# A change to a kernel

A Trainium2 kernel in raw Bass. Each change is traced through the code before it is run; then its result is given, and at the end why.

## The inputs

From the reference program:

~~~python
kernel_name = 'mk_seq_preln_d1_jaxref_r8_96ab4f'
~~~

The reference program's inputs, by name, type and shape:

~~~text
L0_attn_x: float32 [1, 2048, 128]
L0_attn_Wq: float32 [128, 128]
L0_attn_bq: float32 [128]
L0_attn_Wk: float32 [128, 128]
L0_attn_bk: float32 [128]
L0_attn_Wv: float32 [128, 128]
L0_attn_bv: float32 [128]
L0_attn_Wo: float32 [128, 128]
L0_attn_bo: float32 [128]
L0_ffn_w_gate: float32 [352, 128]
L0_ffn_w_up: float32 [352, 128]
L0_ffn_w_down: float32 [128, 352]
~~~

## The kernel

This version passes the check below. Lines that stand in the diff are not repeated here, as marked.

~~~python
import concourse.bass as bass
from concourse import mybir
from contextlib import ExitStack
def preln_attention_fp4_ffn_kernel(nc, x, Wq, bq, Wk, bk, Wv, bv, Wo, bo, w_gate, w_up, w_down, out):
    fp32, fp16 = mybir.dt.float32, mybir.dt.float16
    ALU, ACT, AX = mybir.AluOpType, mybir.ActivationFunctionType, mybir.AxisListType
    P = 128
    S, D = x.shape[1], x.shape[2]
    NT = S // P
    INNER = w_gate.shape[0]
    BLOCK = 16
    WROWS = 88
    WT = INNER // WROWS
    QC = D + INNER
# ... lines 15 to 21 stand in the diff
    x_rows = x[0, :, :].rearrange("(p i) d -> p i d", i=NT)
    out_rows = out[0, :, :].rearrange("(p i) d -> p i d", i=NT)
    ctx = ExitStack()
    with ctx:
        def sb(name, shape, dt=fp32):
            return ctx.enter_context(nc.sbuf_tensor(name, shape, dt))
        def sem(name):
            return ctx.enter_context(nc.semaphore(name))
        x_sb = sb("x_sb", [P, NT, D])
        xbo = sb("xbo", [P, NT, D])
        w_in = sb("w_in", [P, 4, D])
        bias_col = sb("bias_col", [P, 3])
        bo_rows = sb("bo_rows", [P, D])
        ident = sb("ident", [P, P])
        minus_half = sb("minus_half", [P, NT])
        stats1 = sb("stats1", [P, NT, 6])
        mv1 = sb("mv1", [P, NT, 2])
        rstd1 = sb("rstd1", [P, NT])
        xnT_hi = sb("xnT_hi", [P, S], fp16)
        xnT_lo = sb("xnT_lo", [P, S], fp16)
        wT_hi = sb("wT_hi", [P, 3, D], fp16)
        wT_lo = sb("wT_lo", [P, 3, D], fp16)
        woT = sb("woT", [P, D])
        kT_hi = sb("kT_hi", [P, S], fp16)
        kT_lo = sb("kT_lo", [P, S], fp16)
        qT_hi = sb("qT_hi", [P, S], fp16)
        qT_lo = sb("qT_lo", [P, S], fp16)
        vo = sb("vo", [P, NT, D])
        wgu_in = sb("wgu_in", [WROWS, 2 * WT, D])
        wd_in = sb("wd_in", [P, INNER])
        wgu_q = sb("wgu_q", [WROWS, 2 * WT, D])
        wgu_a = sb("wgu_a", [WROWS, 2 * WT, D])
        wd_q = sb("wd_q", [P, INNER])
        wd_a = sb("wd_a", [P, INNER])
        wgu_s = sb("wgu_s", [WROWS, 3, 2 * WT * D // BLOCK])
        wd_s = sb("wd_s", [P, 3, INNER // BLOCK])
        wguT = sb("wguT", [P, 2, INNER])
        wdT = sb("wdT", [P, 3, P])
        th1 = sb("th1", [P, 2, S])
        th2 = sb("th2", [P, 2, S])
        rl = sb("rl", [P, 2, S])
        rmax = sb("rmax", [P, 2, 2])
        nbias = sb("nbias", [P, 2])
        theta = sb("theta", [P, 2, S])
        prob = sb("prob", [P, 2, S])
        den = sb("den", [P, 2])
        rden = sb("rden", [P, 2])
        probT = sb("probT", [P, 2, S])
        xn = probT[:, 0, :].rearrange("p (i d) -> p i d", d=D)
        vT = prob[:, 1, :]
        x2 = sb("x2", [P, D])
        st2 = sb("st2", [P, 6])
        mv2 = sb("mv2", [P, 2])
        ve2 = sb("ve2", [P, 1])
        rs2 = sb("rs2", [P, 1])
        qsrc = sb("qsrc", [P, QC])
        qsc = sb("qsc", [P, 3, QC // BLOCK])
        qv = sb("qv", [P, QC])
        qa = sb("qa", [P, QC])
        qdst = sb("qdst", [P, 2, BANK])
# ... lines 82 to 88 stand in the diff
        RING = 4
        ps_pv, ps_dn = ps[:, 6, 0:D], ps[:, 7, 0:D]
        ps_gate, ps_up = ps[:, 2, 0:INNER], ps[:, 3, 0:INNER]
        s_xin = [sem(f"s_xin{c}") for c in range(4)]
        s_w = sem("s_w")
        s_bias = sem("s_bias")
# ... lines 95 to 101 stand in the diff
        s_rstd1 = sem("s_rstd1")
        s_xn = sem("s_xn")
        s_xbo = sem("s_xbo")
        s_job = sem("s_job")
        s_up_hi = sem("s_up_hi")
        s_up_lo = sem("s_up_lo")
        s_wq = sem("s_wq")
        s_qk = sem("s_qk")
        s_tanh = sem("s_tanh")
        s_relu = sem("s_relu")
        s_nb = sem("s_nb")
        s_u = sem("s_u")
        s_theta = sem("s_theta")
        s_exp = sem("s_exp")
        s_pt = sem("s_pt")
        s_ptc = sem("s_ptc")
        s_pv = sem("s_pv")
        s_x2 = sem("s_x2")
        s_keep = sem("s_keep")
        s_rden = sem("s_rden")
        s_c = sem("s_c")
        s_ve = sem("s_ve")
        s_rs = sem("s_rs")
        s_q = sem("s_q")
        s_abs = sem("s_abs")
        s_wabs = sem("s_wabs")
        s_xhq = sem("s_xhq")
        s_ft = sem("s_ft")
        s_fc = sem("s_fc")
        s_gate = sem("s_gate")
        s_up = sem("s_up")
        s_tg = sem("s_tg")
        s_ga = sem("s_ga")
        s_h = sem("s_h")
        s_dn = sem("s_dn")
        s_y = sem("s_y")
        block = ctx.enter_context(nc.Block())
        def wait(eng, s, v):
            if not (isinstance(v, int) and v <= 0):
                eng.wait_ge(s, v)
        def tile(t, i):
            return t[:, bass.ds(i, 1), :].rearrange("p a n -> p (a n)")
        def over(t):
            return t.rearrange("p (b a) -> p b a", a=1).broadcast_to([t.shape[0], t.shape[1], BLOCK])
# ... lines 146 to 154 stand in the diff
                body(j, 0, lambda off: True)
                body(j + 1, 1, lambda off: True)
            for j in range(first + 2 * pairs, NT + LAST):
                body(j, j % 2, lambda off, j=j: 0 <= j - off < NT)
        JOB_BANK = [0, 1, 2, 3, 4, 5, 6, 7, 0, 1, 4, 5, 6, 7, 4, 5, 6, 7, 4, 5, 6, 7, 6, 7]
        JOBS = len(JOB_BANK)
        HAS_LO = [n <= 9 or 18 <= n <= 20 for n in range(JOBS)]
        def jobs_of(slot):
            return {0: range(10, 14), 1: range(14, 21), 2: range(21, JOBS)}.get(slot, ())
        X_JOBS = (0, 1, 3, 4)
        X_DONE = (1, 2, 4, 5)
        def projection(n):
            if n < 9:
                return 0, n - 5
            if n == 9:
                return 1, 0
            return (2, n - 10) if n < 14 else (1, n - 17)
        def lo_done(n):
            return sum(HAS_LO[:n + 1])
        @block.sync
        def _(sp):
            for c in range(4):
                sp.dma_start(x_sb[:, 4 * c:4 * c + 4, :], x_rows[:, 4 * c:4 * c + 4, :]).then_inc(s_xin[c], 16)
            for n, b in enumerate((bk, bq, bv)):
                sp.dma_start(bias_col[:, n:n + 1], b.rearrange("(p a) -> p a", a=1)).then_inc(s_bias, 16)
            sp.dma_start(bo_rows[:, :], bo.rearrange("(a n) -> a n", a=1).broadcast_to([P, D])).then_inc(s_bo, 16)
            for a, w in enumerate((w_gate, w_up)):
                sp.dma_start(wgu_in[:, WT * a:WT * a + WT, :],
# ... lines 183 to 194 stand in the diff
            pool.wait_ge(s_zero, 1)
            nc.gpsimd.affine_select(out=ident[:, :], in_=ident[:, :], compare_op=ALU.not_equal, fill=1.0,
                                    base=0, pattern=[[-1, P]], channel_multiplier=1).then_inc(s_ident, 1)
            nc.gpsimd.memset(minus_half[:, :], -0.5)
            nc.gpsimd.memset(qdst[:, :, QC:BANK], 0.0).then_inc(s_zero, 1)
            pool.wait_ge(s_zero, 2)
            for c in range(4):
                pool.wait_ge(s_ln1, 9 * (c + 1))
                nc.gpsimd.tensor_tensor(rstd1[:, 4 * c:4 * c + 4], mv1[:, 4 * c:4 * c + 4, 1],
                                        minus_half[:, 0:4], ALU.pow).then_inc(s_rstd1, 1)
            pool.wait_ge(s_bo, 16)
            for i in range(NT):
                if i % 4 == 0:
                    pool.wait_ge(s_xin[i // 4], 16)
                nc.gpsimd.tensor_tensor(xbo[:, i, :], x_sb[:, i, :], bo_rows[:, :], ALU.add).then_inc(s_xbo, 1)
            def theta_half(j, par, h):
                pool.wait_ge(s_u, 2 * j + h + 1)
                cols = slice(h * HALF, (h + 1) * HALF)
# ... lines 213 to 229 stand in the diff
            slots(pool, body)
        @block.scalar
        def _(act):
            for n, w in enumerate((Wk, Wq, Wv, Wo)):
                act.dma_start(w_in[:, n, :], w).then_inc(s_w, 16)
            act.wait_ge(s_ident, 1)
            nc.scalar.activation(den[:, 0:1], ident[:, 0:1], ACT.Exp)
            def copy_out(n):
                act.wait_ge(s_job, n + 1)
                bank = ps[:, JOB_BANK[n], :]
                if n == 2:
                    nc.scalar.copy(wT_hi[:, :, :], bank[:, 0:3 * D].rearrange("p (w n) -> p w n", w=3))
                    ins = nc.scalar.copy(woT[:, :], bank[:, 3 * D:4 * D])
                elif n < 5:
                    g = X_JOBS.index(n)
                    ins = nc.scalar.copy(xnT_hi[:, g * BANK:(g + 1) * BANK], bank)
                elif n < 14 or 18 <= n <= 20:
                    kind, g = projection(n)
                    dst = (kT_hi, qT_hi, vT)[kind]
                    if n == 5:
                        act.wait_ge(s_bias, 48)
                    ins = nc.scalar.activation(dst[:, g * BANK:(g + 1) * BANK], bank, ACT.Identity,
                                               bias=bias_col[:, kind:kind + 1])
                elif n < 18:
                    g = n - 14
                    ins = nc.scalar.copy(vo[:, 4 * g:4 * g + 4, :], bank.rearrange("p (i n) -> p i n", i=4))
                elif n < 23:
                    ins = nc.scalar.copy(wguT[:, n - 21, :], bank[:, 0:INNER])
                else:
                    nc.scalar.copy(wdT[:, 0:2, :], bank[:, 0:2 * P].rearrange("p (t n) -> p t n", t=2))
                    ins = nc.scalar.copy(wdT[0:INNER - 2 * P, 2, :], bank[0:INNER - 2 * P, 2 * P:3 * P])
# ... lines 261 to 272 stand in the diff
                    wait(act, s_pv, j - 3)
# ... lines 274 to 315 stand in the diff
                        nc.scalar.activation(wgu_a[:, :, :], wgu_q[:, :, :], ACT.Abs, scale=MAGIC).then_inc(s_wabs, 1)
                    if j == 1:
                        act.wait_ge(s_wq, 11)
# ... lines 319 to 324 stand in the diff
            def quantize(src, sc, v, a, steps, base, magnitudes, count):
                amax, scale, inv = sc[:, 0, :], sc[:, 1, :], sc[:, 2, :]
                nc.vector.tensor_reduce(amax, blocks(src), AX.X, ALU.max, apply_absolute_value=True).then_inc(steps, 1)
                yield
                dve.wait_ge(steps, base + 1)
                nc.vector.tensor_scalar(scale, amax, 1.0 / 6.0, 1e-12, ALU.mult, ALU.max).then_inc(steps, 1)
                yield
                dve.wait_ge(steps, base + 2)
                nc.vector.reciprocal(inv, scale).then_inc(steps, 1)
                yield
                dve.wait_ge(steps, base + 3)
                nc.vector.scalar_tensor_tensor(out=blocks(v), in0=blocks(src), scalar=SHRINK, in1=over(inv),
                                               op0=ALU.mult, op1=ALU.mult).then_inc(steps, 1)
                yield
                dve.wait_ge(magnitudes, count)
                nc.vector.scalar_tensor_tensor(out=v, in0=a, scalar=FLOOR * MAGIC, in1=v,
                                               op0=ALU.max, op1=ALU.add).then_inc(steps, 1)
                yield
                dve.wait_ge(steps, base + 5)
                nc.vector.scalar_tensor_tensor(out=v, in0=a, scalar=FLOOR * MAGIC, in1=v,
                                               op0=ALU.max, op1=ALU.subtract, reverse1=True).then_inc(steps, 1)
                yield
            def normalize(c):
                dve.wait_ge(s_rstd1, c + 1)
                for i in range(4 * c, 4 * c + 4):
                    nc.vector.tensor_scalar(xn[:, i, :], x_sb[:, i, :], mv1[:, i, 0:1], rstd1[:, i:i + 1],
                                            ALU.subtract, ALU.mult).then_inc(s_xn, 1)
            for c in range(4):
                dve.wait_ge(s_xin[c], 16)
                for i in range(4 * c, 4 * c + 4):
                    nc.vector.bn_stats(stats1[:, i, :], x_sb[:, i, :]).then_inc(s_ln1, 1)
                for i in range(4 * c, 4 * c + 4):
                    dve.wait_ge(s_ln1, 9 * c + i % 4 + 1)
                    nc.vector.bn_aggr(mv1[:, i, :], stats1[:, i, :]).then_inc(s_ln1, 1)
                dve.wait_ge(s_ln1, 9 * c + 8)
                nc.vector.tensor_scalar(mv1[:, 4 * c:4 * c + 4, 1], mv1[:, 4 * c:4 * c + 4, 1], EPS, None,
                                        ALU.add).then_inc(s_ln1, 1)
                if c > 0:
                    normalize(c - 1)
            normalize(3)
            def remainder(n):
                dve.wait_ge(s_up_hi, n + 1)
                bank = ps[:, JOB_BANK[n], :]
                if n == 2:
                    ins = nc.vector.tensor_tensor(wT_lo[:, :, :], bank[:, 0:3 * D].rearrange("p (w n) -> p w n", w=3),
                                                  wT_hi[:, :, :], ALU.subtract)
                elif n < 5:
                    g = X_JOBS.index(n)
                    cols = slice(g * BANK, (g + 1) * BANK)
                    ins = nc.vector.tensor_tensor(xnT_lo[:, cols], bank, xnT_hi[:, cols], ALU.subtract)
                else:
                    kind, g = projection(n)
                    hi, lo = ((kT_hi, kT_lo), (qT_hi, qT_lo))[kind]
                    cols = slice(g * BANK, (g + 1) * BANK)
                    ins = nc.vector.scalar_tensor_tensor(out=lo[:, cols], in0=bank, scalar=bias_col[:, kind:kind + 1],
                                                         in1=hi[:, cols], op0=ALU.add, op1=ALU.subtract)
                ins.then_inc(s_up_lo, 1)
            for n in range(10):
                remainder(n)
            def rows(t):
                return t[:, :, :].rearrange("p t k -> p (t k)")
            def weights():
                dve.wait_ge(s_wgu, 32)
                dve.wait_ge(s_wd, 16)
                for src, sc, v, a, base, count in ((rows(wgu_in), wgu_s, rows(wgu_q), rows(wgu_a), 0, 1),
                                                   (wd_in[:, :], wd_s, wd_q[:, :], wd_a[:, :], 7, 2)):
                    yield from quantize(src, sc, v, a, s_wq, base, s_wabs, count)
                    dve.wait_ge(s_wq, base + 6)
# ... lines 393 to 418 stand in the diff
                nc.vector.tensor_scalar(tile(xbo, i), x2[:, :], 1.0, None, ALU.mult).then_inc(s_keep, 1)
                nc.vector.bn_stats(st2[:, :], x2[:, :]).then_inc(s_c, 1)
                yield
                dve.wait_ge(s_c, b + 1)
                yield
                nc.vector.bn_aggr(mv2[:, :], st2[:, :]).then_inc(s_c, 1)
                yield
                dve.wait_ge(s_c, b + 2)
                nc.vector.tensor_scalar(ve2[:, :], mv2[:, 1:2], EPS, None, ALU.add).then_inc(s_ve, 1)
                yield
                dve.wait_ge(s_rs, i + 1)
                nc.vector.tensor_scalar(qsrc[:, 0:D], x2[:, :], mv2[:, 0:1], rs2[:, :],
                                        ALU.subtract, ALU.mult).then_inc(s_c, 1)
                yield
            def stage_d(i, par):
                dve.wait_ge(s_tg, i + 1)
                nc.vector.scalar_tensor_tensor(out=ga[:, :], in0=tg[:, par, :], scalar=1.0, in1=ps_gate,
                                               op0=ALU.add, op1=ALU.mult).then_inc(s_ga, 1)
                yield
                dve.wait_ge(s_ga, i + 1)
                dve.wait_ge(s_up, i + 1)
                nc.vector.scalar_tensor_tensor(out=qsrc[:, D:QC], in0=ga[:, :], scalar=0.5, in1=ps_up,
                                               op0=ALU.mult, op1=ALU.mult).then_inc(s_h, 1)
# ... lines 442 to 491 stand in the diff
                    for n in jobs_of(j):
                        if HAS_LO[n]:
                            remainder(n)
            slots(dve, body)
        @block.tensor
        def _(pe):
            def job(n):
                for m in range(n):
                    if JOB_BANK[m] == JOB_BANK[n]:
                        before = m
                if n > 0 and JOB_BANK[n] in JOB_BANK[:n]:
                    pe.wait_ge(s_up_hi, before + 1)
                    if HAS_LO[before]:
                        pe.wait_ge(s_up_lo, lo_done(before))
                bank = ps[:, JOB_BANK[n], :]
                if n == 2:
                    pe.wait_ge(s_w, 64)
                    for w in range(4):
                        ins = nc.tensor.transpose(bank[:, w * D:(w + 1) * D], w_in[:, w, :], ident[:, :])
                elif n < 5:
                    g = X_JOBS.index(n)
                    for i in range(4 * g, 4 * g + 4):
                        pe.wait_ge(s_xn, i + 1)
                        ins = nc.tensor.transpose(bank[:, (i % 4) * P:(i % 4 + 1) * P], xn[:, i, :], ident[:, :])
                elif n < 14 or 18 <= n <= 20:
                    kind, g = projection(n)
                    pe.wait_ge(s_up_lo, max(X_DONE[g], 3))
                    cols = slice(g * BANK, (g + 1) * BANK)
                    for k, (w, xt) in enumerate(((wT_hi, xnT_hi), (wT_lo, xnT_hi), (wT_hi, xnT_lo))):
                        ins = nc.tensor.matmul(bank, w[:, kind, :], xt[:, cols], start=k == 0, stop=k == 2)
                elif n < 18:
                    g = n - 14
                    pe.wait_ge(s_up_hi, 11 + g)
                    for i in range(4 * g, 4 * g + 4):
                        ins = nc.tensor.matmul(bank[:, (i % 4) * D:(i % 4 + 1) * D], vT[:, i * P:(i + 1) * P],
                                               woT[:, :], start=True, stop=True)
                elif n < 23:
                    pe.wait_ge(s_wq, 7)
                    for t in range(WT):
                        ins = nc.tensor.transpose(bank[:, t * WROWS:(t + 1) * WROWS], wgu_q[:, (n - 21) * WT + t, :],
                                                  ident[0:WROWS, 0:WROWS])
                else:
                    pe.wait_ge(s_wq, 14)
                    for t in range(3):
                        m = min(P, INNER - t * P)
                        ins = nc.tensor.transpose(bank[0:m, t * P:(t + 1) * P], wd_q[:, t * P:t * P + m], ident[:, :])
                ins.then_inc(s_job, 1)
            pe.wait_ge(s_ident, 1)
            for n in range(10):
# ... lines 541 to 552 stand in the diff
                        c = slice(b * BANK, (b + 1) * BANK)
# ... lines 554 to 563 stand in the diff
                                              prob[:, par, t * P:(t + 1) * P], ident[:, :])
# ... lines 565 to 633 stand in the diff
_OUTS = [((1, 2048, 128), 'float32')]
def kernel(**inputs):
    import numpy as _np
    import concourse.bacc as _bacc
    from concourse import mybir as _mybir
    from concourse.bass_utils import run_bass_kernel_spmd as _run
    nc = _bacc.Bacc("TRN2", target_bir_lowering=False, num_devices=1)
    arrays, args = {}, []
    for name in _INS:
        a = _np.ascontiguousarray(inputs[name])
        arrays[f"in_{name}_dram"] = a
        args.append(nc.dram_tensor(f"in_{name}_dram", a.shape, _mybir.dt.from_np(a.dtype), kind="ExternalInput").ap())
    for i, (shape, dtype) in enumerate(_OUTS):
        dt = _mybir.dt.from_np(_np.dtype(dtype))
        args.append(nc.dram_tensor(f"out_{i}_dram", shape, dt, kind="ExternalOutput").ap())
    preln_attention_fp4_ffn_kernel(nc, *args)
    r = _run(nc, [arrays], core_ids=[0])
    got = tuple(r.results[0][f"out_{i}_dram"] for i in range(len(_OUTS)))
    return got[0]
~~~

## The check

Each version is built for the chip and then run in the instruction-level simulator with its race detector on. The run must end, and the outputs must be finite and agree with the reference within bounds. A version can fail by a data race, a semaphore race, a deadlock, NaN or inf, wrong values, a read of memory that it has not written, or a refusal by the build. The simulator fills memory that was never written with NaN and refuses most reads of bytes that still belong to an earlier tile. The race detector takes semaphore waits and drains, with what follows from them, as order. Queue order serves between TensorE's matmuls and transposes, except in the row-tile case below; on another engine it does not order a compute instruction's write after an earlier compute instruction's read, whatever the distance. It also counts as data races, when nothing orders them, two engines on one PSUM bank and 32-partition quadrant, reads included; two matmuls from different row tiles of one tiling mode into one bank and quadrant; and two Pool instructions in which different Q7 cores both read or both write the same 16 partitions, the cores being counted from each operand's start partition. A wait on an engine's compute instruction covers its earlier compute instructions. Most reads of SBUF or PSUM bytes last written under another tensor's name are refused, padding included.

## Change 1, to the kernel above

~~~diff
--- before.py
+++ after.py
@@ -15,7 +15,7 @@
     HALF = S // 2
     BANK = 512
     EPS = 1e-5
-    LAST = 7
+    LAST = 8
     SHRINK = 1.0 - 2.0 ** -22
     MAGIC = 2.0 ** 22
     FLOOR = 1.25
@@ -82,7 +82,6 @@
         ffT = sb("ffT", [P, 2, BANK])
         tg = sb("tg", [P, 2, INNER])
         ga = sb("ga", [P, INNER])
-        yo = sb("yo", [P, 2, D])
         ps = ctx.enter_context(nc.psum_tensor("ps", [P, 8, BANK], fp32))
         flat = ps[:, :, :].rearrange("p b n -> p (b n)")
         scores = [flat[:, 0:HALF], flat[:, HALF:S]]
@@ -95,7 +94,7 @@
         s_bo = sem("s_bo")
         s_wgu = sem("s_wgu")
         s_wd = sem("s_wd")
-        s_store = [sem(f"s_store{n}") for n in range(2)]
+        s_store = sem("s_store")
         s_zero = sem("s_zero")
         s_ident = sem("s_ident")
         s_ln1 = sem("s_ln1")
@@ -146,9 +145,9 @@
         def blocks(t):
             return t.rearrange("p (b e) -> p b e", e=BLOCK)
         def quant_cols(live):
-            return slice(0 if live(3) else D, QC if live(5) else D)
+            return slice(0 if live(4) else D, QC if live(6) else D)
         def slots(eng, body):
-            first, pairs = LAST + 1, (NT - LAST - 1) // 2
+            first, pairs = LAST, (NT - LAST) // 2
             for j in range(first):
                 body(j, j % 2, lambda off, j=j: 0 <= j - off < NT)
             with eng.Fori(first, first + 2 * pairs - 1, 2) as j:
@@ -183,12 +182,11 @@
                              w.rearrange("(t p) k -> p t k", p=WROWS)).then_inc(s_wgu, 16)
             sp.dma_start(wd_in[:, :], w_down).then_inc(s_wd, 16)
             def body(j, par, live):
-                if live(7):
-                    sp.wait_ge(s_y, j - 6)
-                    sp.dma_start(tile(out_rows, j - 7), yo[:, par ^ 1, :]).then_inc(s_store[par ^ 1], 16)
+                if live(8):
+                    sp.wait_ge(s_y, j - 7)
+                    sp.dma_start(tile(out_rows, j - 8), tile(xbo, j - 8)).then_inc(s_store, 16)
             slots(sp, body)
-            for n in range(2):
-                sp.wait_ge(s_store[n], 16 * NT // 2)
+            sp.wait_ge(s_store, 16 * NT)
         @block.gpsimd
         def _(pool):
             nc.gpsimd.memset(ident[:, :], 0.0).then_inc(s_zero, 1)
@@ -213,17 +211,19 @@
                 nc.gpsimd.tensor_tensor(theta[:, par, cols], rl[:, par, cols], th1[:, par, cols],
                                         ALU.add).then_inc(s_theta, 1)
             def body(j, par, live):
-                if live(3):
-                    pool.wait_ge(s_ve, j - 2)
-                    wait(pool, s_c, 3 * (j - 3))
+                if live(4):
+                    pool.wait_ge(s_ve, j - 3)
+                    wait(pool, s_c, 3 * (j - 4))
                     nc.gpsimd.tensor_tensor(rs2[:, :], ve2[:, :], minus_half[:, 0:1], ALU.pow).then_inc(s_rs, 1)
+                if live(1):
+                    wait(pool, s_exp, j - 2)
+                    theta_half(j - 1, par ^ 1, 1)
                 if live(0):
                     wait(pool, s_exp, j - 1)
                     theta_half(j, par, 0)
-                    theta_half(j, par, 1)
-                if live(3) or live(5):
-                    wait(pool, s_ft, j - 4)
-                    pool.wait_ge(s_q, 6 * (j - 3) + 6)
+                if live(4) or live(6):
+                    wait(pool, s_ft, j - 5)
+                    pool.wait_ge(s_q, 6 * (j - 4) + 6)
                     c = quant_cols(live)
                     nc.gpsimd.tensor_tensor(blocks(qdst[:, par, c]), blocks(qv[:, c]),
                                             over(qsc[:, 1, c.start // BLOCK:c.stop // BLOCK]), ALU.mult).then_inc(s_xhq, 1)
@@ -261,12 +261,12 @@
                 ins.then_inc(s_up_hi, 1)
             for n in range(10):
                 copy_out(n)
-            def tanhs(j, par, h):
+            def tanhs(i, buf, h):
                 cols = slice(h * HALF, (h + 1) * HALF)
-                act.wait_ge(s_qk, 2 * j + h + 1)
-                wait(act, s_theta, 2 * (j - 2) + h + 1)
-                nc.scalar.activation(th1[:, par, cols], scores[h], ACT.Tanh, scale=0.5)
-                nc.scalar.activation(th2[:, par, cols], scores[h], ACT.Tanh).then_inc(s_tanh, 1)
+                act.wait_ge(s_qk, 2 * i + h + 1)
+                wait(act, s_theta, 2 * (i - 2) + h + 1)
+                nc.scalar.activation(th1[:, buf, cols], scores[h], ACT.Tanh, scale=0.5)
+                nc.scalar.activation(th2[:, buf, cols], scores[h], ACT.Tanh).then_inc(s_tanh, 1)
             def evacuate(j, par, g):
                 act.wait_ge(s_pt, 4 * (j - 2) + g + 1)
                 if g == 0:
@@ -274,42 +274,10 @@
                 bank = RING + (par + g + (g > 1)) % 2
                 nc.scalar.copy(probT[:, par, g * BANK:(g + 1) * BANK], ps[:, bank, :]).then_inc(s_ptc, 1)
             def body(j, par, live):
+                if live(1):
+                    tanhs(j - 1, par ^ 1, 1)
                 if live(0):
                     tanhs(j, par, 0)
-                if live(5):
-                    act.wait_ge(s_gate, j - 4)
-                    wait(act, s_ga, j - 6)
-                    nc.scalar.activation(tg[:, par, :], ps_gate, ACT.Tanh, scale=0.5).then_inc(s_tg, 1)
-                if isinstance(j, int) and j == 2:
-                    act.wait_ge(s_up_hi, 14)
-                    act.wait_ge(s_job, 18)
-                if live(1):
-                    act.wait_ge(s_theta, 2 * j)
-                    act.wait_ge(s_nb, j)
-                    wait(act, s_pt, 4 * (j - 2))
-                    wait(act, s_rden, j - 2)
-                    nc.scalar.activation(prob[:, par ^ 1, :], theta[:, par ^ 1, :], ACT.Exp, scale=0.1,
-                                         bias=nbias[:, par ^ 1:(par ^ 1) + 1],
-                                         accum_out=den[:, par ^ 1:(par ^ 1) + 1]).then_inc(s_exp, 1)
-                if live(2):
-                    evacuate(j, par, 0)
-                    evacuate(j, par, 1)
-                if live(0):
-                    tanhs(j, par, 1)
-                if live(4) or live(6):
-                    act.wait_ge(s_ft, j - 3)
-                    bank = ps[:, RING + par, :]
-                    lo, hi = (0 if live(4) else D), (BANK if live(6) else D)
-                    wait(act, s_up, j - 5 if live(4) else NT)
-                    wait(act, s_dn, j - 7)
-                    nc.scalar.copy(ffT[:, par, lo:hi], bank[:, lo:hi]).then_inc(s_fc, 1)
-                if live(2):
-                    evacuate(j, par, 2)
-                    evacuate(j, par, 3)
-                if live(3) or live(5):
-                    act.wait_ge(s_q, 6 * (j - 3) + 4)
-                    cols = quant_cols(live)
-                    nc.scalar.activation(qa[:, cols], qv[:, cols], ACT.Abs, scale=MAGIC).then_inc(s_abs, 1)
                 if isinstance(j, int):
                     if j == 0:
                         act.wait_ge(s_wq, 4)
@@ -319,6 +287,34 @@
                         nc.scalar.activation(wd_a[:, :], wd_q[:, :], ACT.Abs, scale=MAGIC).then_inc(s_wabs, 1)
                     for n in jobs_of(j):
                         copy_out(n)
+                if live(6):
+                    act.wait_ge(s_gate, j - 5)
+                    wait(act, s_ga, j - 7)
+                    nc.scalar.activation(tg[:, par, :], ps_gate, ACT.Tanh, scale=0.5).then_inc(s_tg, 1)
+                if isinstance(j, int) and j == 3:
+                    act.wait_ge(s_up_hi, 14)
+                    act.wait_ge(s_job, 18)
+                if live(2):
+                    act.wait_ge(s_theta, 2 * (j - 1))
+                    act.wait_ge(s_nb, j - 1)
+                    wait(act, s_pt, 4 * (j - 3))
+                    wait(act, s_rden, j - 3)
+                    nc.scalar.activation(prob[:, par, :], theta[:, par, :], ACT.Exp, scale=0.1,
+                                         bias=nbias[:, par:par + 1], accum_out=den[:, par:par + 1]).then_inc(s_exp, 1)
+                    evacuate(j, par, 0)
+                    evacuate(j, par, 1)
+                if live(5) or live(7):
+                    act.wait_ge(s_ft, j - 4)
+                    bank = ps[:, RING + par, :]
+                    lo, hi = (0 if live(5) else D), (BANK if live(7) else D)
+                    nc.scalar.copy(ffT[:, par, lo:hi], bank[:, lo:hi]).then_inc(s_fc, 1)
+                if live(4) or live(6):
+                    act.wait_ge(s_q, 6 * (j - 4) + 4)
+                    cols = quant_cols(live)
+                    nc.scalar.activation(qa[:, cols], qv[:, cols], ACT.Abs, scale=MAGIC).then_inc(s_abs, 1)
+                if live(2):
+                    evacuate(j, par, 2)
+                    evacuate(j, par, 3)
             slots(act, body)
         @block.vector
         def _(dve):
@@ -393,26 +389,26 @@
                     nc.vector.tensor_tensor(blocks(v), blocks(v), over(sc[:, 1, :]), ALU.mult).then_inc(s_wq, 1)
                     yield
             weight_steps = weights()
-            def relu(j, par, h):
+            def relu(i, buf, h):
                 cols = slice(h * HALF, (h + 1) * HALF)
-                dve.wait_ge(s_tanh, 2 * j + h + 1)
-                wait(dve, s_theta, 2 * (j - 2) + h + 1)
+                dve.wait_ge(s_tanh, 2 * i + h + 1)
+                wait(dve, s_theta, 2 * (i - 2) + h + 1)
                 if h == 0:
-                    wait(dve, s_nb, j - 1)
-                nc.vector.tensor_scalar(rl[:, par, cols], scores[h], 0.0, None, ALU.max, ALU.max,
-                                        accum_out=rmax[:, par, h:h + 1]).then_inc(s_relu, 1)
-            def tanh_sum(j, par, h):
+                    wait(dve, s_nb, i - 1)
+                nc.vector.tensor_scalar(rl[:, buf, cols], scores[h], 0.0, None, ALU.max, ALU.max,
+                                        accum_out=rmax[:, buf, h:h + 1]).then_inc(s_relu, 1)
+            def tanh_sum(i, buf, h):
                 cols = slice(h * HALF, (h + 1) * HALF)
-                dve.wait_ge(s_tanh, 2 * j + h + 1)
-                nc.vector.scalar_tensor_tensor(out=th1[:, par, cols], in0=th2[:, par, cols], scalar=1.5,
-                                               in1=th1[:, par, cols], op0=ALU.mult, op1=ALU.add).then_inc(s_u, 1)
+                dve.wait_ge(s_tanh, 2 * i + h + 1)
+                nc.vector.scalar_tensor_tensor(out=th1[:, buf, cols], in0=th2[:, buf, cols], scalar=1.5,
+                                               in1=th1[:, buf, cols], op0=ALU.mult, op1=ALU.add).then_inc(s_u, 1)
             def stage_c(i, par):
                 b = 3 * i
                 dve.wait_ge(s_pv, i + 1)
                 dve.wait_ge(s_rden, i + 1)
                 if isinstance(i, int):
                     dve.wait_ge(s_xbo, i + 1)
-                nc.vector.scalar_tensor_tensor(out=x2[:, :], in0=ps_pv, scalar=rden[:, par ^ 1:(par ^ 1) + 1],
+                nc.vector.scalar_tensor_tensor(out=x2[:, :], in0=ps_pv, scalar=rden[:, par:par + 1],
                                                in1=tile(xbo, i), op0=ALU.mult, op1=ALU.add).then_inc(s_x2, 1)
                 yield
                 dve.wait_ge(s_x2, i + 1)
@@ -442,50 +438,49 @@
                 yield
             def body(j, par, live):
                 def layernorm():
-                    if live(3):
-                        yield from stage_c(j - 3, par)
+                    if live(4):
+                        yield from stage_c(j - 4, par)
                 def quantization():
-                    if live(3):
-                        dve.wait_ge(s_c, 3 * (j - 2))
-                    if live(5):
-                        dve.wait_ge(s_h, j - 4)
-                    if live(3) or live(5):
-                        wait(dve, s_xhq, j - 3)
+                    if live(4):
+                        dve.wait_ge(s_c, 3 * (j - 3))
+                    if live(6):
+                        dve.wait_ge(s_h, j - 5)
+                    if live(4) or live(6):
+                        wait(dve, s_xhq, j - 4)
                         c = quant_cols(live)
                         yield from quantize(qsrc[:, c], qsc[:, :, c.start // BLOCK:c.stop // BLOCK], qv[:, c],
-                                            qa[:, c], s_q, 6 * (j - 3), s_abs, j - 2)
+                                            qa[:, c], s_q, 6 * (j - 4), s_abs, j - 3)
                 ln, quant = layernorm(), quantization()
-                hidden = stage_d(j - 5, par) if live(5) else iter(())
+                hidden = stage_d(j - 6, par) if live(6) else iter(())
                 def advance(steps, count):
                     for _ in range(count):
                         next(steps, None)
-                if live(2):
-                    dve.wait_ge(s_exp, j - 1)
-                    nc.vector.reciprocal(rden[:, par:par + 1], den[:, par:par + 1]).then_inc(s_rden, 1)
+                advance(ln, 3)
+                if live(1):
+                    relu(j - 1, par ^ 1, 1)
+                    dve.wait_ge(s_relu, 2 * j)
+                    wait(dve, s_exp, j - 2)
+                    nc.vector.tensor_scalar(nbias[:, par ^ 1:(par ^ 1) + 1], rmax[:, par ^ 1, 0:1],
+                                            rmax[:, par ^ 1, 1:2], -0.1, ALU.max, ALU.mult).then_inc(s_nb, 1)
+                advance(ln, 2)
+                if live(1):
+                    tanh_sum(j - 1, par ^ 1, 1)
                 if live(0):
                     relu(j, par, 0)
-                advance(ln, 2)
-                advance(hidden, 1)
+                advance(hidden, 2)
                 advance(ln, 1)
-                advance(hidden, 1)
-                advance(ln, 2)
+                advance(quant, 4)
+                if live(3):
+                    dve.wait_ge(s_exp, j - 2)
+                    nc.vector.reciprocal(rden[:, par ^ 1:(par ^ 1) + 1],
+                                         den[:, par ^ 1:(par ^ 1) + 1]).then_inc(s_rden, 1)
                 if live(0):
                     tanh_sum(j, par, 0)
-                advance(ln, 1)
-                advance(quant, 4)
-                if live(7):
-                    dve.wait_ge(s_dn, j - 6)
-                    dve.wait_ge(s_keep, j - 6)
-                    wait(dve, s_store[par ^ 1], 8 * (j - 8 + par))
-                    nc.vector.tensor_tensor(yo[:, par ^ 1, :], ps_dn, tile(xbo, j - 7), ALU.add).then_inc(s_y, 1)
-                if live(0):
-                    relu(j, par, 1)
-                    dve.wait_ge(s_relu, 2 * j + 2)
-                    wait(dve, s_exp, j - 1)
-                    nc.vector.tensor_scalar(nbias[:, par:par + 1], rmax[:, par, 0:1], rmax[:, par, 1:2], -0.1,
-                                            ALU.max, ALU.mult).then_inc(s_nb, 1)
-                    tanh_sum(j, par, 1)
                 advance(quant, 3)
+                if live(8):
+                    dve.wait_ge(s_dn, j - 7)
+                    dve.wait_ge(s_keep, j - 7)
+                    nc.vector.tensor_tensor(tile(xbo, j - 8), ps_dn, tile(xbo, j - 8), ALU.add).then_inc(s_y, 1)
                 if isinstance(j, int) and j < 2:
                     for _ in range(7):
                         next(weight_steps, None)
@@ -541,12 +536,12 @@
                 job(n)
             pe.wait_ge(s_up_hi, 10)
             pe.wait_ge(s_up_lo, lo_done(9))
-            def scores_half(j, h):
-                wait(pe, s_tanh, 2 * (j - 1) + h + 1)
-                wait(pe, s_relu, 2 * (j - 1) + h + 1)
+            def scores_half(i, h):
+                wait(pe, s_tanh, 2 * (i - 1) + h + 1)
+                wait(pe, s_relu, 2 * (i - 1) + h + 1)
                 if h == 1:
-                    wait(pe, s_h, j - 4)
-                cols = bass.ts(j, P)
+                    wait(pe, s_h, i - 5)
+                cols = bass.ts(i, P)
                 for q, k, first, last in ((qT_hi, kT_hi, True, False), (qT_hi, kT_lo, False, False),
                                           (qT_lo, kT_hi, False, True)):
                     for b in range(HALF // BANK):
@@ -554,10 +549,7 @@
                         kc = slice(h * HALF + b * BANK, h * HALF + (b + 1) * BANK)
                         ins = nc.tensor.matmul(scores[h][:, c], q[:, cols], k[:, kc], start=first, stop=last)
                 ins.then_inc(s_qk, 1)
-            def transposes(j, par, g, free):
-                if g == 0:
-                    pe.wait_ge(s_exp, j - 1)
-                free()
+            def transposes(j, par, g):
                 bank = RING + (par + g + (g > 1)) % 2
                 for t in range(4 * g, 4 * g + 4):
                     ins = nc.tensor.transpose(ps[:, bank, (t % 4) * P:(t % 4 + 1) * P],
@@ -565,69 +557,73 @@
                 ins.then_inc(s_pt, 1)
             def values(j, par, half):
                 if half == 0:
-                    wait(pe, s_x2, j - 2)
+                    wait(pe, s_x2, j - 3)
+                    pe.wait_ge(s_ptc, 4 * (j - 2))
                 for t in range(8 * half, 8 * half + 8):
-                    if t % 4 == 0:
-                        pe.wait_ge(s_ptc, 4 * (j - 2) + t // 4 + 1)
-                    ins = nc.tensor.matmul(ps_pv, probT[:, par, t * P:(t + 1) * P], vo[:, t, :],
+                    ins = nc.tensor.matmul(ps_pv, probT[:, par ^ 1, t * P:(t + 1) * P], vo[:, t, :],
                                            start=t == 0, stop=t == NT - 1)
                 if half == 1:
                     ins.then_inc(s_pv, 1)
             def body(j, par, live):
-                ffn = live(4) or live(6)
-                if isinstance(j, int) and j == 2:
-                    pe.wait_ge(s_up_hi, 21)
-                    pe.wait_ge(s_up_lo, lo_done(20))
+                if live(1):
+                    scores_half(j - 1, 1)
                 if live(0):
                     scores_half(j, 0)
+                if isinstance(j, int):
+                    for n in jobs_of(j):
+                        job(n)
+                    if j == 2:
+                        pe.wait_ge(s_up_hi, JOBS)
+                        pe.wait_ge(s_up_lo, lo_done(20))
                 if live(3):
-                    values(j - 1, par ^ 1, 1)
-                if live(5) or live(7):
-                    pe.wait_ge(s_fc, j - 4)
-                if isinstance(j, int) and j == 5:
-                    pe.wait_ge(s_up_hi, JOBS)
-                if live(5):
-                    wait(pe, s_h, j - 5)
+                    values(j, par, 0)
+                if live(6) or live(8):
+                    pe.wait_ge(s_fc, j - 5)
+                if live(6):
+                    wait(pe, s_h, j - 6)
                     pe.wait_ge(s_relu, 2 * j if live(1) else 2 * NT)
                     nc.tensor.matmul(ps_gate, ffT[:, par ^ 1, 0:D], wguT[:, 0, :],
                                      start=True, stop=True).then_inc(s_gate, 1)
                     nc.tensor.matmul(ps_up, ffT[:, par ^ 1, 0:D], wguT[:, 1, :], start=True, stop=True).then_inc(s_up, 1)
-                if live(7):
-                    wait(pe, s_y, j - 7)
+                if live(8):
+                    if isinstance(j, int):
+                        wait(pe, s_y, j - 8)
                     for t in range(3):
                         m = min(P, INNER - t * P)
                         ins = nc.tensor.matmul(ps_dn, ffT[0:m, par ^ 1, D + t * P:D + (t + 1) * P], wdT[0:m, t, :],
                                                start=t == 0, stop=t == 2)
                     ins.then_inc(s_dn, 1)
+                if live(3):
+                    values(j, par, 1)
+                ffn = live(5) or live(7)
                 if live(2):
-                    transposes(j, par, 0, lambda: wait(pe, s_ptc, 4 * (j - 3) + 3))
-                    transposes(j, par, 1, lambda: wait(pe, s_ptc, 4 * (j - 3) + 4))
-                if live(0):
-                    scores_half(j, 1)
+                    pe.wait_ge(s_exp, j - 1)
+                    wait(pe, s_ptc, 4 * (j - 3) + 3)
+                    transposes(j, par, 0)
+                    wait(pe, s_ptc, 4 * (j - 3) + 4)
+                    transposes(j, par, 1)
                 if ffn:
                     if live(2):
                         pe.wait_ge(s_ptc, 4 * (j - 2) + 1)
                     else:
                         pe.wait_ge(s_ptc, 4 * NT)
-                        pe.wait_ge(s_fc, j - 4)
+                        pe.wait_ge(s_fc, j - 5)
                     bank = RING + par
-                    pe.wait_ge(s_xhq, j - 3)
+                    pe.wait_ge(s_xhq, j - 4)
                     if isinstance(j, int):
                         pe.wait_ge(s_zero, 2)
-                    for t in range(0 if live(4) else 1, 4 if live(6) else 1):
+                    for t in range(0 if live(5) else 1, 4 if live(7) else 1):
                         ins = nc.tensor.transpose(ps[:, bank, t * P:(t + 1) * P], qdst[:, par ^ 1, t * P:(t + 1) * P],
                                                   ident[:, :])
                     ins.then_inc(s_ft, 1)
                 if live(2):
-                    transposes(j, par, 2, lambda: pe.wait_ge(s_ptc, 4 * (j - 2) + 2))
-                    transposes(j, par, 3, lambda: pe.wait_ge(s_fc, j - 3) if ffn else pe.wait_ge(s_ptc, 4 * (j - 2) + 1))
-                if isinstance(j, int):
-                    for n in jobs_of(j):
-                        job(n)
-                    if j == 2:
-                        pe.wait_ge(s_up_hi, 23)
-                if live(2):
-                    values(j, par, 0)
+                    pe.wait_ge(s_ptc, 4 * (j - 2) + 2)
+                    transposes(j, par, 2)
+                    if ffn:
+                        pe.wait_ge(s_fc, j - 4)
+                    else:
+                        pe.wait_ge(s_ptc, 4 * (j - 2) + 1)
+                    transposes(j, par, 3)
             slots(pe, body)
 _INS = ['L0_attn_x', 'L0_attn_Wq', 'L0_attn_bq', 'L0_attn_Wk', 'L0_attn_bk', 'L0_attn_Wv', 'L0_attn_bv',
         'L0_attn_Wo', 'L0_attn_bo', 'L0_ffn_w_gate', 'L0_ffn_w_up', 'L0_ffn_w_down']
~~~

### Trace

1. The diff, in order.
   - `LAST` goes from 7 to 8.
   - Buffer `yo` goes, and the two `s_store` semaphores become one.
   - `quant_cols` and `slots` are re-offset.
   - SP stores `tile(xbo, j - 8)`.
   - Pool: offsets grow by one, and half 1 of theta moves to the next slot.
   - ACT: half 1 of the tanhs moves a slot, job copies move up, and two ffT waits go.
   - DVE: half 1 of relu/tanh_sum moves a slot, and the output is added in place in `xbo`.
   - PE: half 1 scores (banks 2, 3) move a slot, `values` lags by one more slot, jobs move up, and the `s_y` wait becomes int-only.

2. Slots: `first` is 8 and `pairs` is 4, so `Fori(8, 15, 2)` has the same bounds as before, and j = 16..23 follow. Offset 8 gives item 0 at j=8 and item 15 at j=23, so every `True` in the loop is honest.

3. Do the shared counters keep their order? ACT runs `tanhs(j - 1, ..., 1)` and then `tanhs(j, par, 0)`. DVE does the same for relu and tanh_sum, Pool for theta and PE for scores. Item i half h is still count 2i+h+1 on `s_qk`, `s_tanh`, `s_relu`, `s_u` and `s_theta`.

4. Slot 0. PE does scores(0,0) and then jobs 10–13. ACT does tanhs(0,0), waits for `s_wq` 4, takes Abs and copies. DVE does relu(0,0) and tanh_sum(0,0); its fourth weight step gives `s_wq` 4 and its fifth waits for `s_wabs` 1. No cycle.
   Slot 1: scores(1,0) needs `s_relu` 1, which slot 0 gave. Job 14 needs `s_up_hi` 11. ACT's wait for 11 on `s_wq` precedes DVE's need of `s_wabs` 2, and remainders 18–20 follow.
   Slot 2: job 22 reuses bank 6 after remainder 20. `pe.wait_ge(s_up_hi, JOBS)` waits only on copies ACT makes before its Exp. All of it ends.

5. Do views over `prob` and `probT` get overwritten early? vT is `prob[:, 1, :]`, first overwritten by Exp of item 1 at j=3. `act.wait_ge(s_job, 18)` at `j == 3` covers jobs 14–17, its last readers. `xn` in `probT[:, 0]` is overwritten at j=2 behind `s_pt`, and the PE had read it long before.

6. Banks 2 and 3, shared by half 1 scores, gate and up. At j=10, scores(9,1) waits for `s_h` 4: item 3, whose gate ran in slot 9. Gate of item 4 then waits for `s_relu` 20, which is relu(9,1); that relu itself waited for `s_tanh` 20, so both readers are done. ACT reads gate before `s_tg`, and DVE reads after it. At j=16 the scores wait for `s_h` 10; from j=17 gate waits for 32. Ordered.

7. Ring banks at par=0: T0 in 4, T1 in 5, FFN in 4, T2 in 5, T3 in 4. The previous odd slot ended with T2 in 4 and T3 in 5.
   - T0 and T1 wait for `4 * (j - 3) + 3` and `+ 4`.
   - FFN waits for `4 * (j - 2) + 1`, and T2 for `+ 2`.
   - T3 waits for `s_fc` j-4, ACT's copy of this slot.

   ACT's order is evacuate 0, 1, ffT, Abs, evacuate 2, 3, which matches. At j=18 the waits are 64 and `s_fc` 13; at j=20, 15 covers slot 18's copy, count 14.

8. The removed ffT waits. ACT writes `ffT[:, par]` in slot j; its last readers are gate, up and dn of PE slot j-1. The copy waits for `s_ft` j-4, a PE transpose issued after them. The Trainium skill says matmuls start and complete in program order, so that wait covers them.

9. `if isinstance(j, int): wait(pe, s_y, j - 8)` leaves dn in the loop without a direct wait. Can dn at j=9 overwrite bank 7 while DVE still reads item 0? That read is DVE's slot 8 output add. Gate in slot 9 waited for `s_relu` 18, set by relu(8,1), which DVE issues in slot 9 after that add; a wait on an engine's compute instruction covers its earlier compute instructions. At j=22, 23, where no gate runs, j is an int and the `s_y` wait stands. Covered both ways.

10. Output in `xbo`: the add waits for `s_keep` j-7, so its input is x2 kept for item j-8. SP waits for `s_y` j-7 before it stores, and nobody writes that row again. `s_store` is waited on only at 16·16 = 256, the sum of all increments, so no partial count can satisfy it. `stage_c` at j=8 (item 4) has no `s_xbo` wait; Pool filled all 16 rows before any theta, and x2 follows theta through Exp, transposes and `s_pv`.

11. Parities and softmax. Exp at j is item j-2, parity par: theta count 2(j-1), `s_nb` j-1, `s_pt` 4(j-3), `s_rden` j-3, each the right item. The reciprocal takes item j-3 at `par ^ 1`, and `stage_c(j - 4, par)` reads `rden[:, par]`. `values` reads `probT[:, par ^ 1]` after `s_ptc` 4(j-2), all four evacuations; `evacuate` g=0 waits for `s_pv` j-3, item j-4. Pool's theta writes wait for `s_exp` j-2 and j-1, the readers two items back.

12. Between halves of `values`, gate, up and dn run in banks 2, 3 and 7, so bank 6's group keeps its bits: the Trainium skill's PSUM page says `first_mm` clears only the bank it writes.

13. Generators. `stage_c` has six yields, and the advances are 3+2+1; `quantize` has six, advanced 4+3; hidden has two. `quantize`'s own wait on base+5 finishes its reads of qsrc before the next h or x̂ is written. qdst: Pool waits for `s_ft` j-5, PE slot j-1, which read that half. Last trips: `s_fc` totals 18 at slot 22, as dn at j=23 needs.

14. A cycle within a middle slot? DVE starts on `s_pv` j-3 (PE slot j-1). PE needs `s_x2` j-3 and `s_relu` 2j, both early in DVE. ACT tg needs gate; DVE hidden needs tg. Pool's rs2 needs `s_ve`, issued before DVE waits for `s_rs`. Abs needs the FFN transposes, which need `s_xhq` j-4 from slot j-1. PE's dn precedes DVE's output add. No loop closes.

15. No fault found. The riskiest access is dn into bank 7 inside the loop; it is closed by `pe.wait_ge(s_relu, 2 * j if live(1) else 2 * NT)`. Next comes the ffT write, closed by `act.wait_ge(s_ft, j - 4)`. What remains is a long count or a builder limit on dynamic `xbo` slices in the store. The forecast is a pass.

Verdict before the run: it passes the check (chance of passing: 84 in 100).

### Result

The version passed the check.

## Why change 1 passed

A near version deadlocked:

~~~text
DeadlockException: Deadlock detected!
simulate(): machine quiescent with 14 timeline(s) still parked — deadlock:
  Core 0: ACT waits for PE, PE waits for ACT.
  The program has branches, so an instruction said to be still to come may never run.
  Core 0: ACT is stuck at I-388 (TensorCopy, kernel.py:275): s_pt (Sem127) is 0 and must be >= 1. PE I-1699 (Matmult, kernel.py:555) would add 1, but comes 8 instructions after I-1689, where PE is stuck; 39 more instructions would add to it.
  Core 0: PE is stuck at I-1689 (EventSemaphore, just befo
~~~

From that version to this one:

~~~diff
--- before.py
+++ after.py
@@ -279,4 +279,13 @@
                 if live(0):
                     tanhs(j, par, 0)
+                if isinstance(j, int):
+                    if j == 0:
+                        act.wait_ge(s_wq, 4)
+                        nc.scalar.activation(wgu_a[:, :, :], wgu_q[:, :, :], ACT.Abs, scale=MAGIC).then_inc(s_wabs, 1)
+                    if j == 1:
+                        act.wait_ge(s_wq, 11)
+                        nc.scalar.activation(wd_a[:, :], wd_q[:, :], ACT.Abs, scale=MAGIC).then_inc(s_wabs, 1)
+                    for n in jobs_of(j):
+                        copy_out(n)
                 if live(6):
                     act.wait_ge(s_gate, j - 5)
@@ -307,13 +316,4 @@
                     evacuate(j, par, 2)
                     evacuate(j, par, 3)
-                if isinstance(j, int):
-                    if j == 0:
-                        act.wait_ge(s_wq, 4)
-                        nc.scalar.activation(wgu_a[:, :, :], wgu_q[:, :, :], ACT.Abs, scale=MAGIC).then_inc(s_wabs, 1)
-                    if j == 1:
-                        act.wait_ge(s_wq, 11)
-                        nc.scalar.activation(wd_a[:, :], wd_q[:, :], ACT.Abs, scale=MAGIC).then_inc(s_wabs, 1)
-                    for n in jobs_of(j):
-                        copy_out(n)
             slots(act, body)
         @block.vector
~~~

The place most easily broken is the setup work mixed into the first slots. In slot 2 PE runs jobs 21–23 and then `pe.wait_ge(s_up_hi, JOBS)`, which is 24, before its first `transposes(j, par, 0)`. Job 23 reuses bank 7 and itself waits for `s_up_hi` 22, the copy of job 21. ACT must therefore copy those jobs before it waits on `s_pt`. Here `for n in jobs_of(j): copy_out(n)` stands ahead of Exp and `evacuate(j, par, 0)`, so it does.

The near version has that loop after `evacuate(j, par, 3)`. In slot 2, ACT then reaches evacuate with `s_pt` still 0, as the message says of I-388, while PE is stuck at I-1689, ahead of the transpose I-1699 that would add 1. The message is cut before PE's semaphore. By the code it is job 23's wait for `s_up_hi` 22: the copies through job 20 were made in slot 1, and the copy of job 21 is queued behind the stuck evacuate. The `JOBS` wait comes later and is not reached. Slots 0 and 1 escape, since `live(2)` is false there.

The deciding rule comes from the code and is shown by the message: each engine stops at its first unmet wait, so two queues that each hold the other's increment further on never move.

The other risk, dn without its `s_y` wait in the loop, is held by `s_relu` 2j: DVE issues that relu after the previous slot's output add.

On a chip. No chip run of this version is shown, and a pass in the simulator leaves that open.

The trace in hindsight. Step 4 decided it: "waits only on copies ACT makes before its Exp" is exactly the order that the near version lacks. Step 9 closes the other real risk, and its numbers recount: `s_relu` 18 at j=9 is relu(8,1), after slot 8's add.

Step 1 has one false detail: "`values` lags by one more slot". Only half 0 moved; half 1 handled item j-3 in slot j before the change too. Nothing later rests on it, and step 11 uses item j-3 correctly.

The recounts in steps 6, 7 and 13 hold: `s_h` 4 at j=10, `s_fc` 13 and 14 around slot 18, and 18 at slot 22. The pass settles step 15's doubts about a long count and the dynamic `xbo` slices, in the simulator and build.

To carry over. When one-off setup jobs share the slots of a software pipeline, check for each slot that the engine which evacuates a job does so before its first wait on work that the producer issues only after waiting for that evacuation.
